# GRU kernel: separate residual buffer for the last output pairs, and reordered first-turn work on the scalar and vector engines

A Trainium2 kernel in raw Bass, reviewed for correctness before it was run.

## The reference

~~~python
import numpy as np
import jax
import jax.numpy as jnp
def _softmax(x, axis=-1):
    return jax.nn.softmax(x, axis=axis)
def _gelu(x):
    return jax.nn.gelu(x, approximate=True)
def _silu(x):
    return jax.nn.silu(x)
def _sigmoid(x):
    return jax.nn.sigmoid(x)
def _layernorm(x, axis=-1, eps=1e-05):
    m = jnp.mean(x, axis=axis, keepdims=True)
    v = jnp.var(x, axis=axis, keepdims=True)
    return (x - m) / jnp.sqrt(v + eps)
def _scatter_add(tgt, idx, src, axis=0):
    return tgt.at[idx].add(src)
def _segment_sum(src, seg, n):
    return jax.ops.segment_sum(src, seg, n)
kernel_name = 'mk_cond_resid_d1_seqx_r2_73e926'
def setup_inputs(seed: int=0):
    np.random.seed(seed)
    _w = jnp.asarray
    def _rec_inputs():
        import jax
        import jax.numpy as jnp
        _rk = jax.random.key(seed)
        x = 0.0001044 + 1 * jax.random.normal(jax.random.fold_in(_rk, 1), (16, 512, 512), jnp.float32)
        _lenS = 512 - jax.random.randint(jax.random.fold_in(_rk, 7), (16,), 0, max(1, 512 // 4) + 1, jnp.int32)
        _lenS2 = 512 - jax.random.randint(jax.random.fold_in(_rk, 8), (16,), 0, max(1, 512 // 4) + 1, jnp.int32)
        cond_1024 = 0.00141218 + 0.997886 * jax.random.normal(jax.random.fold_in(_rk, 11), (16, 512), jnp.float32)
        return (x, cond_1024)
    x, cond_1024 = _rec_inputs()
    def _L0_cond_setup():
        import jax, jax.numpy as jnp
        import numpy as np
        B, T, C = (64, 256, 512)
        key = jax.random.key(seed)
        ks = jax.random.split(key, 17)
        s_in = 1.0 / np.sqrt(C)
        def lin(kw, kb, fan_in):
            s = 1.0 / np.sqrt(fan_in)
            W = jax.random.uniform(kw, (C, fan_in), jnp.float32, -s, s)
            b = jax.random.uniform(kb, (C,), jnp.float32, -s, s)
            return (W, b)
        Wxz, bxz = lin(ks[0], ks[1], C)
        Whz, bhz = lin(ks[2], ks[3], C)
        Wxr, bxr = lin(ks[4], ks[5], C)
        Whr, bhr = lin(ks[6], ks[7], C)
        Wxh, bxh = lin(ks[8], ks[9], C)
        Whh, bhh = lin(ks[10], ks[11], C)
        Whq, bhq = lin(ks[12], ks[13], C)
        X = jax.random.normal(ks[14], (B, T, C), jnp.float32)
        h0 = jax.random.normal(ks[15], (B, C), jnp.float32)
        return {'X': X, 'h0': h0, 'Wxz': Wxz, 'bxz': bxz, 'Whz': Whz, 'bhz': bhz, 'Wxr': Wxr, 'bxr': bxr, 'Whr': Whr, 'bhr': bhr, 'Wxh': Wxh, 'bxh': bxh, 'Whh': Whh, 'bhh': bhh, 'Whq': Whq, 'bhq': bhq}
    _L0_cond_all = _L0_cond_setup()
    _L0_cond_in = {k: v for k, v in _L0_cond_all.items() if k in ('Wxz', 'bxz', 'Whz', 'bhz', 'Wxr', 'bxr', 'Whr', 'bhr', 'Wxh', 'bxh', 'Whh', 'bhh', 'Whq', 'bhq')}
    del _L0_cond_all
    return {'x': x, 'cond_1024': cond_1024, 'L0_cond_Wxz': _L0_cond_in['Wxz'], 'L0_cond_bxz': _L0_cond_in['bxz'], 'L0_cond_Whz': _L0_cond_in['Whz'], 'L0_cond_bhz': _L0_cond_in['bhz'], 'L0_cond_Wxr': _L0_cond_in['Wxr'], 'L0_cond_bxr': _L0_cond_in['bxr'], 'L0_cond_Whr': _L0_cond_in['Whr'], 'L0_cond_bhr': _L0_cond_in['bhr'], 'L0_cond_Wxh': _L0_cond_in['Wxh'], 'L0_cond_bxh': _L0_cond_in['bxh'], 'L0_cond_Whh': _L0_cond_in['Whh'], 'L0_cond_bhh': _L0_cond_in['bhh'], 'L0_cond_Whq': _L0_cond_in['Whq'], 'L0_cond_bhq': _L0_cond_in['bhq']}
def reference(x, cond_1024, L0_cond_Wxz, L0_cond_bxz, L0_cond_Whz, L0_cond_bhz, L0_cond_Wxr, L0_cond_bxr, L0_cond_Whr, L0_cond_bhr, L0_cond_Wxh, L0_cond_bxh, L0_cond_Whh, L0_cond_bhh, L0_cond_Whq, L0_cond_bhq):
    import jax
    import jax.numpy as jnp
    def _L0_cond_ref(X, h0, Wxz, bxz, Whz, bhz, Wxr, bxr, Whr, bhr, Wxh, bxh, Whh, bhh, Whq, bhq):
        import jax, jax.numpy as jnp
        import numpy as np
        B, T, C = (64, 256, 512)
        Xz = jnp.einsum('btc,hc->tbh', X, Wxz) + bxz
        Xr = jnp.einsum('btc,hc->tbh', X, Wxr) + bxr
        Xh = jnp.einsum('btc,hc->tbh', X, Wxh) + bxh
        def step(H, xs):
            xz, xr, xh = xs
            Z = jax.nn.sigmoid(xz + H @ Whz.T + bhz)
            R = jax.nn.sigmoid(xr + H @ Whr.T + bhr)
            H_tilda = jnp.tanh(xh + R * H @ Whh.T + bhh)
            H_new = Z * H + (1.0 - Z) * H_tilda
            Y = H_new @ Whq.T + bhq
            return (H_new, Y)
        _, Ys = jax.lax.scan(step, h0, (Xz, Xr, Xh))
        return jnp.transpose(Ys, (1, 0, 2))
    x = x + _L0_cond_ref(x, cond_1024, L0_cond_Wxz, L0_cond_bxz, L0_cond_Whz, L0_cond_bhz, L0_cond_Wxr, L0_cond_bxr, L0_cond_Whr, L0_cond_bhr, L0_cond_Wxh, L0_cond_bxh, L0_cond_Whh, L0_cond_bhh, L0_cond_Whq, L0_cond_bhq)
    return x
_drawn_inputs = setup_inputs
def setup_inputs(seed=0):
    import zlib
    import numpy as np
    out = dict(_drawn_inputs(seed))
    spreads = {}
    factors = {'cond_1024': 3.353,
     'L0_cond_bxz': 22.801,
     'L0_cond_Whz': 4.098,
     'L0_cond_bhz': 24.378,
     'L0_cond_Wxr': 8.0,
     'L0_cond_bxr': 200.0,
     'L0_cond_Whr': 8.0,
     'L0_cond_bhr': 200.0,
     'L0_cond_bxh': 4.701,
     'L0_cond_bhh': 4.614}
    for name, (base, spread) in spreads.items():
        noise = np.random.default_rng([zlib.crc32(name.encode()), seed]).standard_normal(out[name].shape)
        drawn = base * np.exp(spread * noise) if base else spread * noise
        out[name] = jnp.asarray(drawn.astype(out[name].dtype))
    for name, factor in factors.items():
        out[name] = (out[name] * factor).astype(out[name].dtype)
    return out
~~~

## The kernel before

This version passed the check below.

Parts that the change does not touch are left out, as marked.

~~~python
from contextlib import ExitStack
import concourse.bass as bass
from concourse import mybir
F32 = mybir.dt.float32
ALU = mybir.AluOpType
ACT = mybir.ActivationFunctionType
PE = mybir.EngineType.PE
P = 128
G = 4
Q = 32
B = 16
C = G * P
R, Z, H = range(3)
PARTS = [(0, 1), (1, 2), (2, 4)]
N = len(PARTS)
BLOCK = 96
HALF = 2 * BLOCK
COLS = 2 * HALF
X_OF = {1: 4, 2: 5, 3: 3, 4: 6, 5: 0, 6: 1, 7: 2}
W_OF = {1: 4, 2: 5, 3: 6, 4: 3, 5: 0, 6: 1, 7: 2}
X_RAW = {(0, 0): 0, (0, 1): 1, (1, 1): 2, (1, 0): 3}
W_RAW = {(0, 0): 0, (1, 0): 1, (1, 1): 2, (0, 1): 3}
FIRST, SECOND = (1, 2, 4), (5, 6, 7, 3)
PLACE = {b: n for n, b in enumerate(FIRST + SECOND)}
V0, V1, U1, T1, T2, T3, T4 = 4, 5, 6, 0, 1, 2, 3
def gru(nc, x_t, x_res, h0, w_x, w_h, w_q, b_gate, b_out, out):
    turns = x_t.shape[0]
    pairs = 4 * turns
    half = G // 2
    YW = P // 2
    with ExitStack() as ctx:
        def sb(name, shape):
            return ctx.enter_context(nc.sbuf_tensor(name, shape, F32))
        def bank(name):
            return ctx.enter_context(nc.psum_tensor(name, [P, 512], F32))
        def sem(name):
            return ctx.enter_context(nc.semaphore(name))
# ... lines 38 to 42 left out
        ones = sb("ones", [2, Q])
        bias_rows = sb("bias_rows", [P, COLS])
        start_of = sb("start_of", [P, 4, 4 * BLOCK])
        bias_diff = sb("bias_diff", [P, BLOCK])
        bias_out = sb("bias_out", [P, P])
        x_plain = sb("x_plain", [P, 2, 4, P])
        x_all = sb("x_all", [P, 8, P])
        x_sub = sb("x_sub", [P, 4, 7, Q])
        p5_first = sb("p5_first", [P, 3 * BLOCK])
        p5_second = sb("p5_second", [P, 4 * BLOCK])
        z_of = sb("z_of", [P, 4, 7, BLOCK])
        x_parts = sb("x_parts", [P, 4, COLS])
        x_first = sb("x_first", [P, 6, COLS])
        wq_sums = sb("wq_sums", [P, 4, half, G * YW])
        wq_sum = [wq_sums[:, n] for n in range(4)]
        h_sums = sb("h_sums", [P, 4, half, Q])
        h_sum = {n: h_sums[:, n - 1] for n in range(1, 5)}
        q16 = sb("q16", [P, YW])
        q167 = sb("q167", [P, YW])
        bias_q = sb("bias_q", [P, 3 * YW])
        y_io = sb("y_io", [P, 2, P])
        scanned = sb("scanned", [P, 2, G, 3 * B, 2])
        states = scanned[:, :, :, :, 1]
        h0_in = sb("h0_in", [P, G, B])
        zeros = sb("zeros", [P, 512])
        scan_by = sb("scan_by", [P, G, B, 2])
        scan_on = sb("scan_on", [P, G, B, 2])
        z_not, cand, kept = scan_by[:, :, :, 1], scan_on[:, :, :, 0], scan_on[:, :, :, 1]
        reset_state = sb("reset_state", [P, G, 2 * B])
        pre_t = [sb(f"pre_t{g}", [P, G, Q]) for g in range(3)]
        r_gate = sb("r_gate", [P, G, B])
        z_gate = sb("z_gate", [P, G, B])
        u_bank = [bank("u_bank0"), bank("u_bank1")]
        v_bank = bank("v_bank")
        y_bank = bank("y_bank")
        a_bank = bank("a_bank")
        b_bank = bank("b_bank")
        c_bank = bank("c_bank")
        d_bank = bank("d_bank")
        zeros_ready = sem("zeros_ready")
        zeroed = sem("zeroed")
        sums_zeroed = sem("sums_zeroed")
        wx_loaded = [sem("wv_loaded"), sem("wu_loaded")]
# ... lines 86 to 92 left out
        biases_in = sem("biases_in")
        bias_ready = sem("bias_ready")
        start_ready = sem("start_ready")
        h0_loaded = sem("h0_loaded")
# ... lines 97 to 118 left out
        u_put = [sem("u_put0"), sem("u_put1")]
        v_put = [sem("v_put0"), sem("v_put1")]
        kept_ready = sem("kept_ready")
        q_filled = sem("q_filled")
        y_filled = sem("y_filled")
        yt_ready = [sem(f"yt{n}_ready") for n in range(1, 5)]
        bias_q_ready = sem("bias_q_ready")
        ys13_ready = sem("ys13_ready")
        ys2_ready = sem("ys2_ready")
        ys4_ready = sem("ys4_ready")
        q1_done = sem("q1_done")
        q2_done = sem("q2_done")
        q6_done = sem("q6_done")
        q57_done = sem("q57_done")
        q34_done = sem("q34_done")
        q16_copied = sem("q16_copied")
        q167_ready = sem("q167_ready")
        yv_a_put = sem("yv_a_put")
        y_u_put = sem("y_u_put")
        yv_b_put = sem("yv_b_put")
        y_loaded = [sem("y_loaded0"), sem("y_loaded1")]
        y_projected = sem("y_projected")
        y_added = sem("y_added")
        stored = [sem("stored0"), sem("stored1")]
        pre_done = [sem("r_pre_done"), sem("z_pre_done"), sem("h_pre_done")]
        r_turned = [sem(f"r_turned{h}") for h in range(N)]
        z_turned = sem("z_turned")
        h_turned = [sem(f"h_turned{h}") for h in range(N)]
        r_ready = [sem(f"r_ready{h}") for h in range(N)]
        z_ready = sem("z_ready")
        cand_ready = [sem(f"cand_ready{h}") for h in range(N)]
        reset_ready = [sem(f"reset_ready{h}") for h in range(N)]
        state_ready = [sem(f"state_ready{h}") for h in range(N)]
        block = ctx.enter_context(nc.Block())
        Q16_AT, Q5_AT, Q7_AT, Y_AT = 0, YW, 2 * YW, (3 * YW, 3 * YW + P)
        RH = 2 * P
        def flat(t):
            return t.rearrange("p m b -> p (m b)")
        def gate_rows(g, par, rows):
            if g == Z:
                return v_bank[rows, P * par:P * (par + 1)]
            at = 0 if g == R else P
            return u_bank[par][rows, at:at + P]
# ... lines 162 to 173 left out
        def turn_loop(eng, turn):
            turn(0)
            turn(1)
            with eng.Fori(2, turns - 2) as n:
                turn(n)
            turn(turns - 2, begins=False)
            turn(turns - 1, ends=False, begins=False)
        @block.sync
        def _(sp):
            def load_x(k):
                sp.dma_start(x_all[:, 4:8], x_t[k + 2]).then_inc(x_loaded, 16)
            def load_res(k, par):
                sp.dma_start(y_io[:, par], x_res[k]).then_inc(y_loaded[par], 16)
            def store(k, par):
                sp.wait_ge(y_added, k + 1)
                sp.dma_start(out[k], y_io[:, par]).then_inc(stored[par], 16)
            def turn(n, ends=True, begins=True):
                first = isinstance(n, int) and n == 0
                for odd in range(2):
                    i = 2 * n + odd
                    if odd == 0 and begins and not first:
                        sp.wait_ge(x_sub_made, 4 * n)
                        sp.wait_ge(p4a_done, n)
                        load_x(n)
                    if not first:
                        for par in range(2):
                            sp.wait_ge(stored[par], 16 * (i - 1))
                            load_res(2 * i - 2 + par, par)
                    if not first or odd == 1:
                        for par in range(2):
                            store(2 * i - 2 + par, par)
            sp.dma_start(x_plain[:, 0, 0:2], x_t[0][:, 0:2]).then_inc(x_first_loaded, 16)
            sp.dma_start(w_all[:, 4:6], w_x[:, 0:2]).then_inc(wx_loaded[0], 16)
            sp.dma_start(h0_in[:], h0).then_inc(h0_loaded, 16)
            sp.dma_start(w_all[:, 6:8], w_x[:, 2:4]).then_inc(wx_loaded[1], 16)
            sp.dma_start(x_plain[:, 0, 2:4], x_t[0][:, 2:4]).then_inc(x_second_loaded, 16)
            for g in range(3):
                sp.dma_start(wh[g][:], w_h[g]).then_inc(wh_loaded[g], 16)
            sp.dma_start(x_plain[:, 1], x_t[1]).then_inc(x_rest_loaded, 16)
            load_x(0)
            sp.wait_ge(wh_loaded[Z], 16)
            sp.dma_start(wq[:], w_q).then_inc(wq_loaded, 16)
            sp.dma_start(bias_out[:], b_out).then_inc(bias_out_loaded, 16)
            load_res(0, 0)
            load_res(1, 1)
            turn_loop(sp, turn)
            for par in range(2):
                sp.wait_ge(stored[par], 16 * (2 * turns - 1))
                load_res(pairs - 2 + par, par)
            for par in range(2):
                store(pairs - 2 + par, par)
            for par in range(2):
                sp.wait_ge(stored[par], 32 * turns)
        @block.gpsimd
        def _(pool):
            def output_biases():
                pool.wait_ge(bias_out_loaded, 16)
                nc.gpsimd.tensor_copy(bias_q[:, 0:YW], bias_out[:, 0:YW])
                nc.gpsimd.tensor_tensor(bias_q[:, YW:2 * YW], bias_out[:, YW:P], bias_out[:, 0:YW], ALU.subtract)
                nc.gpsimd.memset(bias_q[:, 2 * YW:3 * YW], 0.0).then_inc(bias_q_ready, 1)
            def x_sum(n, k):
                x00, x01, x11, x10 = (x_all[:, 4 + m] for m in range(4))
                s = {m: x_all[:, m - 1] for m in range(1, 5)}
                if n == 1:
                    pool.wait_ge(x_loaded, 16 * (k + 1))
                    nc.gpsimd.tensor_tensor(s[1], x10, x11, ALU.add).then_inc(s_ready[1], 1)
                elif n == 2:
                    pool.wait_ge(s_ready[1], k + 1)
                    nc.gpsimd.tensor_tensor(s[2], s[1], x00, ALU.subtract).then_inc(s_ready[2], 1)
                elif n == 4:
                    pool.wait_ge(s_ready[2], k + 1)
                    nc.gpsimd.tensor_tensor(s[4], x01, s[2], ALU.subtract).then_inc(s_ready[4], 1)
                else:
                    nc.gpsimd.tensor_tensor(s[3], x00, x10, ALU.subtract).then_inc(s_ready[3], 1)
            def x_sub_sum(n, k):
# ... lines 249 to 251 left out
                if n == 1:
                    pool.wait_ge(s_ready[3], k + 1)
                    pool.wait_ge(s_ready[4], k + 1)
                    if not isinstance(k, int) or k > 0:
                        pool.wait_ge(p4d_done, k)
                    nc.gpsimd.tensor_tensor(s[1], b0, b1, ALU.add).then_inc(x_sub_made, 1)
                elif n == 2:
                    pool.wait_ge(x_sub_made, 4 * k + 1)
# ... lines 260 to 265 left out
            def combine(op, made, z, x, k):
                pool.wait_ge(made, 7 * k + op - 1) if op > 1 or not isinstance(k, int) or k > 0 else None
                of = {1: (x(0, 0), z(1), z(2)), 2: (z(6), z(1), z(6)), 3: (z(3), z(5), z(3)),
                      4: (x(0, 1), z(6), z(3)), 5: (z(7), z(6), z(7)), 6: (x(1, 0), z(7), z(4)),
                      7: (x(1, 1), z(7), z(5))}[op]
                nc.gpsimd.tensor_tensor(*of, ALU.add).then_inc(made, 1)
            def part(i, l, row=None, cols=None):
                at = HALF * cols + BLOCK * l
# ... lines 274 to 325 left out
            def start_values():
                pool.wait_ge(bias_ready, 1)
                b1v, b2v, b1u, b2u = (bias_rows[:, BLOCK * m:BLOCK * (m + 1)] for m in range(4))
                to = [start_of[:, m, 0:BLOCK] for m in range(4)]
                nc.gpsimd.tensor_copy(to[0], b1v)
# ... lines 331 to 448 left out
        def _(pe):
# ... lines 450 to 513 left out
            def project_y(par):
                to, at = ((a_bank, 0), (y_bank, Y_AT[1]))[par]
                for m in range(G):
                    for h, (a, _) in enumerate(PARTS):
                        if m == a:
                            pe.wait_ge(state_ready[h], 2 * pairs - 1 + 2 * par)
                    for j in range(G):
                        mm = nc.tensor.matmul(to[Q * j:Q * (j + 1), at:at + P],
# ... lines 522 to 579 left out
            def steps(at, x_gap, within=None, end=False, first=False):
                for c in range(4):
# ... lines 582 to 585 left out
                    if first and c == 0:
                        plain_to(2, a_bank)
                    recur(Z, None, c, first=first and c == 0)
                    if first and c == 0:
# ... lines 590 to 606 left out
            def plain_gap(c):
                if c == 0:
                    pe.wait_ge(x_rest_loaded, 16)
                elif c >= 2:
                    pe.wait_ge(bank_ready, c - 1)
                plain_to(4 + c, (c_bank, d_bank, a_bank, b_bank)[c])
            def batch_begins(c, k):
                if c == 0:
                    pe.wait_ge(a_started, k)
                    x_products(a_bank, 1, FIRST, (0, 1))
                    pe.wait_ge(w_sub_made, 3)
                    x_products(a_bank, 1, FIRST, (2,)).then_inc(p1a_done, 1)
                elif c == 1:
                    pe.wait_ge(b_put_a, k)
                    x_products(a_bank, 6, FIRST, (0, 1))
                    pe.wait_ge(w_sub_made, 9)
                    x_products(a_bank, 6, FIRST, (2,)).then_inc(p6a_done, 1)
                    x_products(b_bank, 2, FIRST).then_inc(p2a_done, 1)
                elif c == 2:
                    pe.wait_ge(c_put_a, k)
                    x_products(a_bank, 7, FIRST, (0, 1))
                    pe.wait_ge(w_sub_made, 15)
                    x_products(a_bank, 7, FIRST, (2,)).then_inc(p7a_done, 1)
                    x_products(c_bank, 3, FIRST, (0, 1))
                else:
# ... lines 632 to 642 left out
            def batch_goes_on(c, k):
                if c == 0:
# ... lines 645 to 648 left out
                    pe.wait_ge(z22a_out, k)
                    x_products(a_bank, 4, FIRST).then_inc(p4a_done, 1)
                elif c == 1:
                    x_products(b_bank, 2, SECOND).then_inc(p2d_done, 1)
# ... lines 653 to 668 left out
            def last_gap(c):
                if c == 0:
                    batch_ends(turns - 2)
            pe.wait_ge(zeros_ready, 1)
            for j in range(G):
# ... lines 674 to 676 left out
            for to, at, cols in ((b_bank, 0, COLS), (u_bank[0], 0, RH), (v_bank, RH, RH), (u_bank[1], 0, RH),
                                 (a_bank, 0, COLS), (c_bank, 0, COLS), (d_bank, 0, COLS)):
                for j in range(G):
                    mm = nc.tensor.matmul(to[Q * j:Q * (j + 1), 0:cols], ones[:], bias_in[:, j, at:at + cols],
# ... lines 681 to 688 left out
            pe.wait_ge(x_second_loaded, 16)
            pe.wait_ge(bias_ready, 1)
            pe.wait_ge(sums_zeroed, 2)
            recur(R, 1, 0, first=True)
# ... lines 693 to 698 left out
            with nc.body("four_steps", valid_engines=[PE]):
                def now():
                    return (pe.snap(halves, min_val=1, max_val=2 * turns),
                            pe.snap(steps_done, min_val=4, max_val=8 * turns))
                def within(c):
                    if c == 1:
                        batch_now.append(pe.snap(batch, min_val=1, max_val=turns))
                        here.append(pe.mark_branch_hint_location())
                    elif c == 2:
# ... lines 708 to 725 left out
                steps(now, batch_gap, within)
                back = pe.br_lt(steps_done, 8 * turns - 12, on_true="four_steps", on_false="last_steps")
                back.branch_hint(here[0])
            nc.switch_bb("last_steps")
            steps(lambda: (2 * turns - 3, 8 * turns - 12), last_gap)
            steps(lambda: (2 * turns - 2, 8 * turns - 8), lambda c: None)
            steps(lambda: (2 * turns - 1, 8 * turns - 4), lambda c: None, end=True)
            project_y(1).then_inc(y_projected, 1)
        @block.scalar
        def _(act):
# ... lines 736 to 752 left out
            def keep_plain(q):
                act.wait_ge(plain_done, q - 1)
                of = (c_bank, d_bank, a_bank, b_bank)[q % 4]
                nc.scalar.copy(x_first[:, q - 2], of[:, 0:COLS]).then_inc(plain_out, 1)
            n_first, n_second = 3 * BLOCK, 4 * BLOCK
            def start_a(k):
                act.wait_ge(x_loaded, 16 * (k + 1))
                if not isinstance(k, int) or k > 0:
                    act.wait_ge(z21a_out, k)
                nc.scalar.copy(a_bank[:, 0:n_first], start_of[:, 0, 0:n_first]).then_inc(a_started, 1)
            def start_d(k):
                if not isinstance(k, int) or k > 0:
# ... lines 765 to 772 left out
            def a_to_b(k):
                act.wait_ge(p1a_done, k + 1)
                act.wait_ge(s_ready[2], k + 1)
                if not isinstance(k, int) or k > 0:
                    act.wait_ge(p5d_out, k)
                nc.scalar.copy(b_bank[:, 0:n_first], a_bank[:, 0:n_first]).then_inc(b_put_a, 1)
            def a_to_c(k):
                act.wait_ge(p6a_done, k + 1)
                act.wait_ge(s_ready[3], k + 1)
                act.wait_ge(s_ready[4], k + 1)
                if not isinstance(k, int) or k > 0:
                    act.wait_ge(z12d_out, k)
                nc.scalar.copy(c_bank[:, 0:n_first], a_bank[:, 0:n_first]).then_inc(c_put_a, 1)
            def d_to_b(k):
                act.wait_ge(p1d_done, k + 1)
# ... lines 788 to 804 left out
            def z21_first(k):
                act.wait_ge(p4a_done, k + 1)
                if not isinstance(k, int) or k > 0:
                    act.wait_ge(made_21, 7 * k)
                nc.scalar.copy(z_place(2, n_first), a_bank[:, 0:n_first]).then_inc(z21a_out, 1)
            def z21_second(k):
                act.wait_ge(p4d_done, k + 1)
# ... lines 812 to 818 left out
            def p5_out_second(k):
                act.wait_ge(p5d_done, k + 1)
                if not isinstance(k, int) or k > 0:
                    act.wait_ge(z22d_out, k)
                    act.wait_ge(z12d_out, k)
                nc.scalar.copy(p5_second[:], b_bank[:, 0:n_second]).then_inc(p5d_out, 1)
            def turn(n, ends=True, begins=True):
                static = isinstance(n, int)
                first = static and n == 0
                last = not ends
                ends = ends and not first
                for s8 in range(8):
                    odd, c = divmod(s8, 4)
                    i, t = 2 * n + odd, 8 * n + s8
                    par, s = divmod(c, 2)
                    mine = slice(B * s, B * (s + 1))
                    p = s8 // 2
                    end = last and odd == 1
                    if s == 0 and (not first or p >= 2):
                        put_v(par, x_part(p, n))
                    if first:
                        for q in {0: (2, 3), 1: (4,), 2: (5,), 3: (6,), 4: (7,)}.get(s8, ()):
                            keep_plain(q)
                    if s8 == 0 and ends:
                        p5_out_first(n - 1)
                        d_to_b(n - 1)
                    elif s8 == 1 and ends:
                        d_to_c(n - 1)
                    elif s8 == 2 and ends:
                        z11_second(n - 1)
                    elif s8 == 3 and ends:
                        z21_first(n - 1)
                    elif s8 == 4 and ends:
                        p5_out_second(n - 1)
                    if s8 == 5 and begins:
                        a_to_b(n)
                    if s8 == 5 and ends:
                        z21_second(n - 1)
                    if s8 == 6 and begins:
                        a_to_c(n)
                    elif s8 == 7 and begins:
                        z11_first(n)
                        start_b_a(n)
# ... lines 862 to 870 left out
                    elif c == 3:
                        if not (first and odd == 0):
                            act.wait_ge(y_added, 2 * i)
                        if not end:
                            copy_q1(i)
                        else:
                            nc.scalar.copy(a_bank[:, 0:P], bias_out[:]).then_inc(y_filled, 1)
                            nc.scalar.copy(y_bank[:, Y_AT[1]:Y_AT[1] + P], bias_out[:]).then_inc(y_filled, 1)
                    for h, (a, b) in enumerate(PARTS):
                        act.wait_ge(r_turned[h], t + 1)
                        nc.scalar.activation(r_gate[:, a:b], pre_t[R][:, a:b, mine], ACT.Sigmoid
                                             ).then_inc(r_ready[h], 1)
                    if first and s8 == 1:
                        for to in (a_bank, b_bank):
                            nc.scalar.copy(to[:, 0:COLS], bias_rows[:]).then_inc(bank_ready, 1)
                    if s8 in (1, 3, 5) and (not first or s8 > 1):
                        put_u(1 - par, x_part(p + 1, n))
                    elif s8 == 7 and not last:
                        put_u(0, x_part(0, n + 1))
                    elif s8 == 2 and ends:
                        start_b_d(n - 1)
                    elif s8 == 4 and begins:
                        if first:
                            act.wait_ge(start_ready, 3)
                        start_a(n)
                    elif s8 == 6 and begins:
                        start_d(n)
                    act.wait_ge(z_turned, t + 1)
                    nc.scalar.activation(z_not, pre_t[Z][:, :, mine], ACT.Sigmoid, scale=-1.0)
                    nc.scalar.activation(z_gate[:], pre_t[Z][:, :, mine], ACT.Sigmoid).then_inc(z_ready, 1)
                    if c == 0:
                        act.wait_ge(q6_done, i + 1)
                        nc.scalar.copy(q16[:], y_bank[:, Q16_AT:Q16_AT + YW]).then_inc(q16_copied, 1)
                    for h, (a, b) in enumerate(PARTS):
                        act.wait_ge(h_turned[h], t + 1)
                        nc.scalar.activation(cand[:, a:b], pre_t[H][:, a:b, mine], ACT.Tanh
                                             ).then_inc(cand_ready[h], 1)
            act.dma_start(bias_in[:], b_gate).then_inc(bias_loaded, 16)
            act.wait_ge(biases_in, 1)
            nc.scalar.copy(bias_rows[:], b_bank[:, 0:COLS]).then_inc(bias_ready, 1)
            turn_loop(act, turn)
        @block.vector
        def _(dve):
            def turn_pre(g, par, part, done):
                a, b = part
                nc.vector.transpose(flat(pre_t[g][:, a:b]), gate_part(g, par, a, b)).then_inc(done, 1)
            def add_y(par, loads, y):
                dve.wait_ge(y_loaded[par], 16 * loads)
                nc.vector.tensor_tensor(y_io[:, par, :], y, y_io[:, par, :], ALU.add).then_inc(y_added, 1)
            def outputs(par):
                return y_bank[:, Y_AT[par]:Y_AT[par] + P]
            def state_sums(i):
                h_a0, h_a1, h_b0, h_b1 = (states[:, par, part * half:(part + 1) * half, B:3 * B]
                                          for par in range(2) for part in range(2))
                for h in range(N):
                    dve.wait_ge(state_ready[h], 4 * i + 1)
                nc.vector.tensor_tensor(h_sum[1][:], h_b0, h_b1, ALU.add)
                nc.vector.tensor_tensor(h_sum[3][:], h_a0, h_b0, ALU.subtract).then_inc(ys13_ready, 1)
                dve.wait_ge(ys13_ready, i)
                nc.vector.tensor_tensor(h_sum[2][:], h_sum[1][:], h_a0, ALU.subtract).then_inc(ys2_ready, 1)
                dve.wait_ge(ys2_ready, i + 1)
                nc.vector.tensor_tensor(h_sum[4][:], h_a1, h_sum[2][:], ALU.subtract).then_inc(ys4_ready, 1)
            def put_y(i):
                q5, q7 = (y_bank[:, at:at + YW] for at in (Q5_AT, Q7_AT))
                dve.wait_ge(q16_copied, i + 1)
                dve.wait_ge(q57_done, i + 1)
                nc.vector.tensor_tensor(q167[:], q16[:], q7, ALU.add).then_inc(q167_ready, 1)
                nc.vector.tensor_tensor(y_bank[:, Y_AT[0] + YW:Y_AT[0] + P], q16[:], q5, ALU.add)
                dve.wait_ge(q167_ready, i)
                nc.vector.tensor_tensor(y_bank[:, Y_AT[1] + YW:Y_AT[1] + P], q167[:], q5, ALU.add).then_inc(y_u_put, 1)
            def output_weight_sum(n, m):
                v, u = (wq[:].rearrange("p m (j c) -> p m j c", j=G)[:, :, :, c:c + YW] for c in (0, YW))
# ... lines 943 to 945 left out
                if n % 2 == 1:
                    dve.wait_ge(yt_ready[n // 2], m + 1)
                nc.vector.tensor_tensor(t[n][:, m], *of, ALU.subtract).then_inc(yt_ready[n], 1)
            made = []
            def sub_sum(slot, *which):
# ... lines 951 to 953 left out
                for m in which:
# ... lines 955 to 958 left out
                    made.append(slot)
                    nc.vector.tensor_tensor(t[m], *of[m], ALU.subtract).then_inc(w_sub_made, 1)
            def w_t4(h):
                at = slice(h * G * HALF, (h + 1) * G * HALF)
                dve.wait_ge(t_ready[T2], 1)
                nc.vector.tensor_tensor(w_all[:, T4, at], w_all[:, V1, at], w_all[:, T2, at], ALU.subtract
                                        ).then_inc(t_ready[T4], 1)
            def z_place(z, lo, hi):
# ... lines 967 to 971 left out
            def z22_first(k):
                dve.wait_ge(p7a_done, k + 1)
                dve.wait_ge(p5a_out, k + 1)
                read_x2(k, 6)
                nc.vector.tensor_tensor(z_place(3, 0, 3), a_bank[:, 0:n_first], p5_first[:], ALU.add
                                        ).then_inc(z22a_out, 1)
            def z12_first(k):
                dve.wait_ge(p3a_done, k + 1)
                dve.wait_ge(p5a_out, k + 1)
                read_x2(k, 6)
                nc.vector.tensor_tensor(z_place(1, 0, 3), c_bank[:, 0:n_first], p5_first[:], ALU.add
                                        ).then_inc(z12a_out, 1)
            def z22_second(k):
                dve.wait_ge(p7d_done, k + 1)
                dve.wait_ge(p5d_out, k + 1)
                read_x2(k, 7)
                nc.vector.tensor_tensor(z_place(3, 3, 7), d_bank[:, 0:n_second], p5_second[:], ALU.add
                                        ).then_inc(z22d_out, 1)
            def z12_second(k):
                dve.wait_ge(p3d_done, k + 1)
                dve.wait_ge(p5d_out, k + 1)
                nc.vector.tensor_tensor(z_place(1, 3, 7), c_bank[:, 0:n_second], p5_second[:], ALU.add
                                        ).then_inc(z12d_out, 1)
            def renew(t, h, par, s):
                a, b = PARTS[h]
                dve.wait_ge(cand_ready[h], t + 1)
                for m in range(a, b):
                    mm = nc.vector.tensor_tensor_scan(
                        scanned[:, par, m, (1 + s) * B:(2 + s) * B, :].rearrange("p b k -> p (b k)"),
                        scan_by[:, m].rearrange("p b k -> p (b k)"), scan_on[:, m].rearrange("p b k -> p (b k)"),
                        0.0, ALU.mult, ALU.add)
                mm.then_inc(state_ready[h], 1)
            def turn(n, ends=True, begins=True):
# ... lines 1005 to 1008 left out
                for s8 in range(8):
# ... lines 1010 to 1015 left out
                    if c == 0 and not begin:
                        state_sums(i)
                    elif c == 2 and begin:
                        dve.wait_ge(q6_done, 1)
                        output_weight_sum(1, 0)
                        output_weight_sum(1, 1)
                    elif c == 2:
                        put_y(i)
                    elif c == 3:
                        dve.wait_ge(q34_done, i + 1)
                        if not begin:
                            if not end:
                                dve.wait_ge(q1_done, i + 1)
                            add_y(0, i, outputs(0))
                            add_y(1, i, outputs(1))
                        else:
                            output_weight_sum(2, 1)
                    if s8 == 1 and ends:
                        z12_first(n - 1)
                    elif s8 == 5 and ends:
                        z12_second(n - 1)
                    if first:
                        for slot, *which in {1: ((V0, 1, 2),), 2: ((V0, 4),), 3: ((T2, 2, 4),), 4: ((V1, 1),),
                                             5: ((T3, 1, 2),), 6: ((U1, 1, 2),), 7: ((T1, 2, 4),)}.get(s8, ()):
                            sub_sum(slot, *which)
                    elif second and s8 == 0:
                        sub_sum(T4, 4)
                    dve.wait_ge(pre_done[R], t + 1)
                    for h in range(N):
                        turn_pre(R, par, PARTS[h], r_turned[h])
                    for h, (a, b) in enumerate(PARTS):
                        dve.wait_ge(r_ready[h], t + 1)
                        nc.vector.tensor_tensor(reset_state[:, a:b, B:2 * B], r_gate[:, a:b], old[:, a:b], ALU.mult
                                                ).then_inc(reset_ready[h], 1)
                    dve.wait_ge(pre_done[Z], t + 1)
                    turn_pre(Z, par, (0, G), z_turned)
                    if s8 == 0 and ends:
                        z22_first(n - 1)
                    elif s8 == 4 and ends:
                        z22_second(n - 1)
                    if first:
                        if s8 == 0:
                            w_t4(0)
                            w_t4(1)
                        elif s8 == 1:
                            dve.wait_ge(sums_zeroed, 2)
                            dve.wait_ge(wq_loaded, 16)
                            output_weight_sum(0, 0)
                            output_weight_sum(0, 1)
                        elif s8 == 2:
                            dve.wait_ge(q57_done, 1)
                            output_weight_sum(2, 0)
                        elif s8 == 3:
                            output_weight_sum(3, 0)
                            output_weight_sum(3, 1)
                        for slot, *which in {2: ((T2, 1),), 4: ((V1, 2, 4),), 5: ((T3, 4),), 6: ((U1, 4), (T1, 1)),
                                             7: ((T4, 1, 2),)}.get(s8, ()):
                            sub_sum(slot, *which)
                    dve.wait_ge(z_ready, t + 1)
                    nc.vector.tensor_tensor(kept, z_gate[:], old, ALU.mult).then_inc(kept_ready, 1)
                    dve.wait_ge(pre_done[H], t + 1)
                    for h in range(N):
                        turn_pre(H, par, PARTS[h], h_turned[h])
                    for h in range(N):
                        renew(t, h, par, s)
            dve.wait_ge(wx_loaded[0], 16)
            dve.wait_ge(wx_loaded[1], 16)
            nc.vector.tensor_tensor(w_all[:, T1], w_all[:, 7], w_all[:, V0], ALU.subtract).then_inc(t_ready[T1], 1)
            dve.wait_ge(t_ready[T1], 1)
            nc.vector.tensor_tensor(w_all[:, T2], w_all[:, U1], w_all[:, T1], ALU.subtract).then_inc(t_ready[T2], 1)
            for ready in (ys2_ready, ys4_ready):
                dve.sem_inc(ready, 1)
            dve.wait_ge(h0_ready, 1)
            for h in range(N):
                dve.sem_inc(state_ready[h], 1)
            turn_loop(dve, turn)
            dve.wait_ge(y_projected, 1)
            add_y(0, 2 * turns, a_bank[:, 0:P])
            dve.wait_ge(y_projected, 2)
            add_y(1, 2 * turns, outputs(1))
_W = "L0_cond_"
def kernel(**inputs):
    import numpy as _np
    import concourse.bacc as _bacc
    from concourse import mybir as _mybir
    from concourse.bass_utils import run_bass_kernel_spmd as _run
    x = _np.asarray(inputs["x"])
    batch, steps, chans = x.shape
    pairs = steps // 2
    def by_block(v):
        return v.reshape(*v.shape[:-1], G, Q, G).swapaxes(-1, -2).reshape(v.shape)
    def weight(name, blocked):
        w = _np.asarray(inputs[_W + name]).T.reshape(P, G, C)
        return by_block(w) if blocked else w
    def bias(name):
        return _np.asarray(inputs[_W + name])
    def in_rows(v):
        return _np.repeat(v.reshape(G, -1), Q, axis=0)
    def in_rhz(r, h, z):
        return _np.concatenate([v.reshape(*v.shape[:-1], G, P) for v in (r, h, z)], axis=-1)
    blocks = x.reshape(batch, steps // 8, 2, 2, 2, P, 2, 2).transpose(1, 5, 2, 6, 3, 7, 4, 0)
# ... lines 1117 to 1119 left out
    data = {
        "x_t": rows.reshape(steps // 8, P, 4, P),
        "x_res": x.reshape(batch, pairs, 2, G, P).transpose(1, 3, 2, 0, 4).reshape(pairs, P, P),
        "h0": _np.asarray(inputs["cond_1024"]).T.reshape(P, G, batch),
        "b_gate": _np.concatenate([b_rhz, b_rhz[..., 2 * P:]], axis=-1),
# ... lines 1125 to 1132 left out
    for name, v in data.items():
        v = _np.ascontiguousarray(v)
        arrays[f"in_{name}"] = v
        a[name] = nc.dram_tensor(f"in_{name}", v.shape, _mybir.dt.from_np(v.dtype), kind="ExternalInput").ap()
    out = nc.dram_tensor("out", (pairs, P, P), _mybir.dt.float32, kind="ExternalOutput").ap()
    gru(nc, a["x_t"], a["x_res"], a["h0"], a["w_x"], [a["w_h" + g] for g in "rzh"], a["w_q"],
        a["b_gate"], a["b_out"], out)
    r = _run(nc, [arrays], core_ids=[0])
    y = _np.asarray(r.results[0]["out"]).reshape(pairs, G, 2, batch, P)
    return _np.ascontiguousarray(y.transpose(3, 0, 2, 1, 4)).reshape(batch, steps, chans)
~~~

## The change

The change shortens the two ends of the kernel. The residual rows of the last two output pairs are fetched at the start into their own buffer `y_last`, so the tail no longer waits for earlier stores and a fresh load before its final adds. At the start, a small Sigmoid on `bias_rows` brings the activation table in early. The first two `keep_plain` copies move from step 0 to step 1, and `w_t4` runs on the vector engine before it waits for the first R gate.

~~~diff
--- before.py
+++ after.py
@@ -60,8 +60,9 @@
         q16 = sb("q16", [P, YW])
         q167 = sb("q167", [P, YW])
         bias_q = sb("bias_q", [P, 3 * YW])
         y_io = sb("y_io", [P, 2, P])
+        y_last = sb("y_last", [P, 2, P])
         scanned = sb("scanned", [P, 2, G, 3 * B, 2])
         states = scanned[:, :, :, :, 1]
         h0_in = sb("h0_in", [P, G, B])
         zeros = sb("zeros", [P, 512])
@@ -136,8 +137,9 @@
         yv_a_put = sem("yv_a_put")
         y_u_put = sem("y_u_put")
         yv_b_put = sem("yv_b_put")
         y_loaded = [sem("y_loaded0"), sem("y_loaded1")]
+        y_last_loaded = [sem("y_last_loaded0"), sem("y_last_loaded1")]
         y_projected = sem("y_projected")
         y_added = sem("y_added")
         stored = [sem("stored0"), sem("stored1")]
         pre_done = [sem("r_pre_done"), sem("z_pre_done"), sem("h_pre_done")]
@@ -215,14 +217,14 @@
             sp.dma_start(wq[:], w_q).then_inc(wq_loaded, 16)
             sp.dma_start(bias_out[:], b_out).then_inc(bias_out_loaded, 16)
             load_res(0, 0)
             load_res(1, 1)
+            for par in range(2):
+                sp.dma_start(y_last[:, par], x_res[pairs - 2 + par]).then_inc(y_last_loaded[par], 16)
             turn_loop(sp, turn)
             for par in range(2):
-                sp.wait_ge(stored[par], 16 * (2 * turns - 1))
-                load_res(pairs - 2 + par, par)
-            for par in range(2):
-                store(pairs - 2 + par, par)
+                sp.wait_ge(y_added, pairs - 1 + par)
+                sp.dma_start(out[pairs - 2 + par], y_last[:, par]).then_inc(stored[par], 16)
             for par in range(2):
                 sp.wait_ge(stored[par], 32 * turns)
         @block.gpsimd
         def _(pool):
@@ -836,9 +838,9 @@
                     end = last and odd == 1
                     if s == 0 and (not first or p >= 2):
                         put_v(par, x_part(p, n))
                     if first:
-                        for q in {0: (2, 3), 1: (4,), 2: (5,), 3: (6,), 4: (7,)}.get(s8, ()):
+                        for q in {1: (2, 3, 4), 2: (5,), 3: (6,), 4: (7,)}.get(s8, ()):
                             keep_plain(q)
                     if s8 == 0 and ends:
                         p5_out_first(n - 1)
                         d_to_b(n - 1)
@@ -907,8 +909,10 @@
                                              ).then_inc(cand_ready[h], 1)
             act.dma_start(bias_in[:], b_gate).then_inc(bias_loaded, 16)
             act.wait_ge(biases_in, 1)
             nc.scalar.copy(bias_rows[:], b_bank[:, 0:COLS]).then_inc(bias_ready, 1)
+            act.wait_ge(bias_ready, 1)
+            nc.scalar.activation(r_gate[:, 0], bias_rows[:, 0:B], ACT.Sigmoid)
             turn_loop(act, turn)
         @block.vector
         def _(dve):
             def turn_pre(g, par, part, done):
@@ -1033,8 +1037,11 @@
                     if s8 == 1 and ends:
                         z12_first(n - 1)
                     elif s8 == 5 and ends:
                         z12_second(n - 1)
+                    if first and s8 == 0:
+                        w_t4(0)
+                        w_t4(1)
                     if first:
                         for slot, *which in {1: ((V0, 1, 2),), 2: ((V0, 4),), 3: ((T2, 2, 4),), 4: ((V1, 1),),
                                              5: ((T3, 1, 2),), 6: ((U1, 1, 2),), 7: ((T1, 2, 4),)}.get(s8, ()):
                             sub_sum(slot, *which)
@@ -1053,12 +1060,9 @@
                         z22_first(n - 1)
                     elif s8 == 4 and ends:
                         z22_second(n - 1)
                     if first:
-                        if s8 == 0:
-                            w_t4(0)
-                            w_t4(1)
-                        elif s8 == 1:
+                        if s8 == 1:
                             dve.wait_ge(sums_zeroed, 2)
                             dve.wait_ge(wq_loaded, 16)
                             output_weight_sum(0, 0)
                             output_weight_sum(0, 1)
@@ -1089,11 +1093,13 @@
             for h in range(N):
                 dve.sem_inc(state_ready[h], 1)
             turn_loop(dve, turn)
             dve.wait_ge(y_projected, 1)
-            add_y(0, 2 * turns, a_bank[:, 0:P])
+            dve.wait_ge(y_last_loaded[0], 16)
+            nc.vector.tensor_tensor(y_last[:, 0, :], a_bank[:, 0:P], y_last[:, 0, :], ALU.add).then_inc(y_added, 1)
             dve.wait_ge(y_projected, 2)
-            add_y(1, 2 * turns, outputs(1))
+            dve.wait_ge(y_last_loaded[1], 16)
+            nc.vector.tensor_tensor(y_last[:, 1, :], outputs(1), y_last[:, 1, :], ALU.add).then_inc(y_added, 1)
 _W = "L0_cond_"
 def kernel(**inputs):
     import numpy as _np
     import concourse.bacc as _bacc
~~~

## The check

The check is the build for the chip, then a run in the instruction-level simulator with its race detector on. The run must end, and the outputs must be finite and agree with the reference within bounds. The ways it can end:

A. it passes
B. a data race: two accesses to the same memory (SBUF, PSUM or DRAM) that nothing orders, a PSUM bank conflict among them
C. a semaphore race: a wait that different increments can meet, or an increment or clear that is not ordered with a wait and can change what the wait sees
D. deadlock or hang: instructions wait on each other for ever, whether the build finds the cycle, the simulator stops, or the run times out
E. NaN or inf turns up in an output or on the way
F. wrong values: finite, but they differ from the reference by more than the check allows
G. a read of memory that was never written or still holds another tile's data, or an access out of bounds
H. the build refuses the kernel: no space, an operand or instruction that the hardware rules do not allow, or a check of the builder such as low-precision accumulation
I. the chip stops the program with an error

## The review, before the run

**Tail counts.** With `pairs = 4 * turns`, the loop loads pairs 0 to `pairs - 3` into `y_io`. These are the two opening `load_res` calls plus `2*i - 2 + par` for i = 2 to 2·turns − 1.
- Each `y_loaded[par]` therefore gets 2·turns − 1 loads, and the largest remaining wait is `16 * loads` with i = 2·turns − 1. The removed load and the removed wait match.
- `y_added` reaches `pairs - 2` in the loop, and the two final adds bring it to `pairs - 1` and `pairs`. The new `sp.wait_ge(y_added, pairs - 1 + par)` equals the old `k + 1`.

**`y_last`.** Two DMAs write disjoint halves on separate semaphores. Vector waits for 16 on each half before its in-place add, and SP waits on `y_added` before it reads. Nothing else touches the buffer. Indices and [128, 128] shapes agree.

**`stored[par]`.** The last store no longer waits for its predecessor, so two DMAs may be in flight on one semaphore. The Trainium skill (DMA: Bandwidth & Descriptors) warns that an intermediate wait is then ambiguous. Here the only later wait is `32 * turns`, the total of all 2·turns stores, so every increment is needed. Earlier waits precede both stores in SP order. The DRAM rows differ.

**Space.** `y_last` costs 1 KiB per partition. The visible tensors, with the hidden weights and `bias_in`, come to roughly 199 KiB of about 208. Two more semaphores stay below the 256 on the core, of which some are reserved.

**`w_t4`.** It still waits for `t_ready[T2]`, which vector itself has already raised. V1 came in under `wx_loaded[0]`, and slot T4 has no earlier user. Readers still follow `t_ready[T4]`. No wait cycle appears.

**`keep_plain(2)` and `keep_plain(3)`.** They wait for `plain_done` 1 and 2, and `keep_plain(4)` at the same step already waited for 3.
- PE's next use of `a_bank` and `b_bank` is `plain_gap` at c = 2 and 3, behind `bank_ready` 1 and 2. Those increments still come later in ACT order.
- PE needs neither copy to reach step 1, as far as the visible lines show.
- The first reader of `x_first[:, 0]` is `put_u` at s8 = 3, two steps later.
- No vector access to `a_bank` or `b_bank` falls in these first steps, so no bank conflict between engines arises.

**Warm-up Sigmoid.** Its read of `bias_rows` is a same-engine read after write, and it is guarded by `act.wait_ge(bias_ready, 1)`. `bias_rows` is fully written, and both operands are [128, 16]. The values in `r_gate[:, 0]` are overwritten by the real gate before `r_ready[0]`, so vector never uses them.

**Least trusted place.** Two ACT pairs now rest on program order alone.
1. The warm-up writes `r_gate[:, 0]` without an increment, and the step 0 activation writes the same bytes. `r_turned[0]` does not depend on the warm-up finishing.
2. `keep_plain(2)` and `keep_plain(3)` read `a_bank` and `b_bank`. In the same step, `nc.scalar.copy(to[:, 0:COLS], bias_rows[:])` overwrites them. Before the change, a full recurrence step lay between, which ordered the two through `r_ready`, vector and PE.

The existing self-waits, such as `act.wait_ge(z21a_out, k)` in `start_a`, show caution about ACT write after read. A strict detector could object to either pair.

The hazard documented in the Trainium skill (VectorE: DVE Perf Modes) is same-engine read after write, and neither pair is one. Both are write after read or write after write on an in-order engine. PE's own successive writes to one PSUM bank already depend on same-engine write order. The order on the chip is therefore likely sound, and the detector probably accepts it.

**Numerics.** The arithmetic and its operand order are unchanged.

Chances: A 66%, B 20%, C 4%, D 3%, E 1%, F 2%, G 1%, H 2%, I 1%.

Forecast: A

## The result

The version failed with a data race.

~~~text
RaceCondition: Single-core race (core 0)
WRITE(r_gate) without proper synchronization with prior op WRITE(r_gate) which is Activation instruction #3, but this WRITE is only synchronized with Activation instructions through #2.
Prior Instruction I-2668 : ACT Activation wait:S[bias_ready]>=1 out=[dt.float32@r_gate_set:[[64, 128], [1, 16]]] in=[dt.float32@bias_rows_set:[[384, 128], [1, 16]], 0, 1, 0] func=ActivationFunctionType.Sigmoid 
Current Instruction I-2670 : ACT Activation wait:S[r_turned0]>=1 out=[dt.float32@r_gate_set:[[64, 128], [1, 16]]] in=[dt.float32@pre_t0_set:[[128, 128], [1, 16]], 0, 1, 0] func=ActivationFunctionType.Sigmoid  update:S[r_ready0]++1
~~~

## The repair

A later version passed the same check. Against the failing version:

~~~diff
--- before.py
+++ after.py
@@ -36,18 +36,19 @@
         def sem(name):
             return ctx.enter_context(nc.semaphore(name))
         w_all = sb("w_all", [P, 8, 2 * G * HALF])
         w_sub = sb("w_sub", [P, 4, 7, G * BLOCK])
         wh = [sb(f"wh{g}", [P, G, C]) for g in range(3)]
         wq = sb("wq", [P, G, C])
         bias_in = sb("bias_in", [2, G, 512])
         ones = sb("ones", [2, Q])
         bias_rows = sb("bias_rows", [P, COLS])
+        sigmoid_first = sb("sigmoid_first", [P, B])
         start_of = sb("start_of", [P, 4, 4 * BLOCK])
         bias_diff = sb("bias_diff", [P, BLOCK])
         bias_out = sb("bias_out", [P, P])
         x_plain = sb("x_plain", [P, 2, 4, P])
         x_all = sb("x_all", [P, 8, P])
         x_sub = sb("x_sub", [P, 4, 7, Q])
         p5_first = sb("p5_first", [P, 3 * BLOCK])
         p5_second = sb("p5_second", [P, 4 * BLOCK])
         z_of = sb("z_of", [P, 4, 7, BLOCK])
@@ -877,18 +878,19 @@
                             copy_q1(i)
                         else:
                             nc.scalar.copy(a_bank[:, 0:P], bias_out[:]).then_inc(y_filled, 1)
                             nc.scalar.copy(y_bank[:, Y_AT[1]:Y_AT[1] + P], bias_out[:]).then_inc(y_filled, 1)
                     for h, (a, b) in enumerate(PARTS):
                         act.wait_ge(r_turned[h], t + 1)
                         nc.scalar.activation(r_gate[:, a:b], pre_t[R][:, a:b, mine], ACT.Sigmoid
                                              ).then_inc(r_ready[h], 1)
                     if first and s8 == 1:
+                        act.wait_ge(plain_out, 2)
                         for to in (a_bank, b_bank):
                             nc.scalar.copy(to[:, 0:COLS], bias_rows[:]).then_inc(bank_ready, 1)
                     if s8 in (1, 3, 5) and (not first or s8 > 1):
                         put_u(1 - par, x_part(p + 1, n))
                     elif s8 == 7 and not last:
                         put_u(0, x_part(0, n + 1))
                     elif s8 == 2 and ends:
                         start_b_d(n - 1)
                     elif s8 == 4 and begins:
@@ -905,19 +907,19 @@
                         nc.scalar.copy(q16[:], y_bank[:, Q16_AT:Q16_AT + YW]).then_inc(q16_copied, 1)
                     for h, (a, b) in enumerate(PARTS):
                         act.wait_ge(h_turned[h], t + 1)
                         nc.scalar.activation(cand[:, a:b], pre_t[H][:, a:b, mine], ACT.Tanh
                                              ).then_inc(cand_ready[h], 1)
             act.dma_start(bias_in[:], b_gate).then_inc(bias_loaded, 16)
             act.wait_ge(biases_in, 1)
             nc.scalar.copy(bias_rows[:], b_bank[:, 0:COLS]).then_inc(bias_ready, 1)
             act.wait_ge(bias_ready, 1)
-            nc.scalar.activation(r_gate[:, 0], bias_rows[:, 0:B], ACT.Sigmoid)
+            nc.scalar.activation(sigmoid_first[:], bias_rows[:, 0:B], ACT.Sigmoid)
             turn_loop(act, turn)
         @block.vector
         def _(dve):
             def turn_pre(g, par, part, done):
                 a, b = part
                 nc.vector.transpose(flat(pre_t[g][:, a:b]), gate_part(g, par, a, b)).then_inc(done, 1)
             def add_y(par, loads, y):
                 dve.wait_ge(y_loaded[par], 16 * loads)
                 nc.vector.tensor_tensor(y_io[:, par, :], y, y_io[:, par, :], ALU.add).then_inc(y_added, 1)
~~~

## Which parts matter

Each of these was run through the same check:

- only the part of the repair at lines 45 to 45 (from `start_of = sb("start_of", [P, 4, 4 * BLOCK])`) of the failing version: failed with a data race, as before
- only the part of the repair at lines 886 to 886 (from `for to in (a_bank, b_bank):`) of the failing version: failed with a data race, as before
- the repair without its part at lines 886 to 886 (from `for to in (a_bank, b_bank):`) of the failing version: failed with a data race ("RaceCondition: Single-core race (core 0) / WRITE(a_bank) without proper synchronization with prior op READ(a_bank) which is Activation instruction #13, but this WRITE is only synchronized with Activation instructions through #12. / Prior Instruction I-2687 : ACT TensorCopy wait:S[plain_done]>=1 out=[dt.float32@x_first_set:[[2304, 128], [1, 384]]] in=[dt.float32@a_bank_set:[[512, 128], [1, 384]]]  update:S[plain_out]++1")
- the repair without its part at lines 914 to 914 (from `nc.scalar.activation(r_gate[:, 0], bias_rows[:, 0:B], ACT.Sigmoid)`) of the failing version: failed with a data race, as before

## Why

The change makes two pairs of scalar-engine instructions touch the same memory with no semaphore that orders them. The tool reported the first, and a partial run exposed the second.

**First pair: `r_gate`.** The new warm-up is `nc.scalar.activation(r_gate[:, 0], bias_rows[:, 0:B], ACT.Sigmoid)`. It has no `.then_inc`, and its printed instruction has no `update` field.

In step 0 the gate activation for `PARTS[0] = (0, 1)` writes the same [128, 16] bytes after `act.wait_ge(r_turned[h], t + 1)`. That wait is satisfied by vector, which waits for `pre_done[R]` from PE, and PE's first recurrence products, `recur(R, 1, 0, first=True)`, come after `pe.wait_ge(bias_ready, 1)`. `bias_ready` is raised by the copy into `bias_rows`, the instruction before the warm-up.

The chain therefore proves that the copy is complete and says nothing about the warm-up. This is the message: the prior op is Activation instruction #3, and the write is synchronized only through #2.

**Second pair: `a_bank`, and `b_bank` in the same form.** The change moves `keep_plain(2)` and `keep_plain(3)` from step 0 to step 1. They read `a_bank` and `b_bank`. Later in step 1, `nc.scalar.copy(to[:, 0:COLS], bias_rows[:])` overwrites both banks.

The latest wait before that overwrite is `r_turned` at 2, which stands for PE's second step. That step follows from the states of step 0, hence from step 0's `cand_ready`. The numbers fit if the left-out lines add no ACT instruction in step 0:
- the warm-up is #3
- the three R gates are #4 to #6
- the two Z activations are #7 and #8
- the `q16` copy is #9
- the three `cand` activations are #10 to #12
- `keep_plain(2)` is #13

The partial run says exactly that: prior read #13, synchronized through #12. The printed `wait:S[plain_done]>=1` also matches q = 2.

In the passing version both reads stood before step 0's R gates. The chain of `r_ready`, vector, PE and `r_turned` covered them.

**The repair.** Two edits do the work.
- Line 914 sends the warm-up to `sigmoid_first`, declared by the edit at line 45. The two writes no longer share memory, so there is nothing left to order.
- The edit at line 886 adds `act.wait_ge(plain_out, 2)`. The first two increments of `plain_out` are those of `keep_plain(2)` and `keep_plain(3)`, the readers of `a_bank` and `b_bank`.

Both are needed. The repair without 914 fails as before, and without 886 it fails on `a_bank`. Line 45 alone only declares a tensor, and it failed as before. Neither edit merely hides a conflict: one removes the shared bytes and the other adds a real completion wait.

The repair leaves the `y_last` buffer, the new tail, the unordered stores and the moved `w_t4` untouched, and that version passes. They have nothing to do with the failure.

The runs do not report `b_bank` by itself. Whether the `b_bank` overwrite would be flagged with a wait of only 1 was not run.

## On a chip

Nothing shown measures these two cases on a chip: ACT's queue is strict FIFO, and the measured stale results are reads after writes. The Trainium skill (ScalarE: Activation LUTs) does say that back-to-back ACTIVATEs overlap by about 93 ns, so issue order alone is no proof of completion. In this code the second `r_gate` write waits for a PE and vector round trip that starts from the same `bias_ready` as the warm-up, and several ACT instructions lie between the bank read and its overwrite, so harm looks unlikely but is not excluded.

## The review in hindsight

The review named both racing pairs and the ordering lost from the earlier version, yet chose A and gave B 20%. The step that went wrong is the one from "Both are write after read or write after write on an in-order engine", which is true, to "the detector probably accepts it". It assumed that the detector treats program order on one engine as completion for every hazard except read after write.

The passing code spoke against that. `start_a` overwrites `a_bank` on ACT after `z21_first` read it on ACT, and it carries `act.wait_ge(z21a_out, k)`. That is a same-engine wait for exactly a write after read. The review quoted this line and set it aside as "caution".

"The values in `r_gate[:, 0]` are overwritten by the real gate before `r_ready[0]`" also rests on program order alone. A warm-up without `.then_inc` cannot be covered by any wait until a later ACT increment, and step 0's first R gate comes before any such increment.

## What to carry to other kernels

When an instruction is added or moved within one engine's stream, list each earlier and each later access to the bytes it touches. For each compute access, pairs of PE's own matmuls apart (unless they write one PSUM bank and quadrant from different row tiles of one tiling mode), find an increment attached to that instruction, or to a later compute instruction of the same engine, which the later instruction's wait chain requires, or an explicit drain between the two. A sequencer-only increment does not show completion unless it stands behind a wait that covers the access or a drain, and a DMA's completion is shown by its own semaphore. Here the race detector did not accept program order on the scalar engine, for write after write in SBUF or for write after read in PSUM. Give a warm-up or dummy instruction its own scratch output, and when a read moves later, check whether the chain that ordered it before its overwrite still starts after it.
